# Interleaving the first two output groups in a pre-LayerNorm GNN kernel: new unit schedule, reordered start-up on every engine, split first rounding, one semaphore for the final stores

A Trainium2 kernel in raw Bass, reviewed for correctness before it was run.

## The reference

~~~python
import numpy as np
import jax
import jax.numpy as jnp
def _softmax(x, axis=-1):
    return jax.nn.softmax(x, axis=axis)
def _gelu(x):
    return jax.nn.gelu(x, approximate=True)
def _silu(x):
    return jax.nn.silu(x)
def _sigmoid(x):
    return jax.nn.sigmoid(x)
def _layernorm(x, axis=-1, eps=1e-05):
    m = jnp.mean(x, axis=axis, keepdims=True)
    v = jnp.var(x, axis=axis, keepdims=True)
    return (x - m) / jnp.sqrt(v + eps)
def _scatter_add(tgt, idx, src, axis=0):
    return tgt.at[idx].add(src)
def _segment_sum(src, seg, n):
    return jax.ops.segment_sum(src, seg, n)
kernel_name = 'mk_adj_preln_d1_adj_r2_21d00f'
def setup_inputs(seed: int=0):
    np.random.seed(seed)
    _w = jnp.asarray
    def _rec_inputs():
        import jax
        import jax.numpy as jnp
        _gk = jax.random.key(seed)
        x = -0.0002928 + 1 * jax.random.normal(jax.random.fold_in(_gk, 1), (4096, 256), jnp.float32)
        _a = jax.random.bernoulli(jax.random.fold_in(_gk, 2), 0.000488281, (4096, 4096))
        _a = jnp.logical_or(_a, jnp.swapaxes(_a, -1, -2))
        _a = jnp.logical_or(_a, jnp.eye(4096, dtype=bool))
        _af = _a.astype(jnp.float32)
        _af = _af * jax.random.uniform(jax.random.fold_in(_gk, 3), (4096, 4096), jnp.float32, 0.05, 1)
        adj = _af
        return (x, adj)
    x, adj = _rec_inputs()
    def _L0_gnn_setup():
        import jax, jax.numpy as jnp
        import numpy as np
        N_NODES = 4096
        DIM = 256
        key = jax.random.key(seed)
        k1, k2, k3, k4 = jax.random.split(key, 4)
        x = jax.random.normal(k1, (N_NODES, DIM), dtype=jnp.float32)
        adj = jax.random.uniform(k2, (N_NODES, N_NODES), dtype=jnp.float32)
        bound = 1.0 / np.sqrt(DIM)
        W = jax.random.uniform(k3, (DIM, DIM), minval=-bound, maxval=bound, dtype=jnp.float32)
        b = jax.random.uniform(k4, (DIM,), minval=-bound, maxval=bound, dtype=jnp.float32)
        return {'x': x, 'adj': adj, 'W': W, 'b': b}
    _L0_gnn_all = _L0_gnn_setup()
    _L0_gnn_in = {k: v for k, v in _L0_gnn_all.items() if k in ('W', 'b')}
    del _L0_gnn_all
    return {'x': x, 'adj': adj, 'L0_gnn_W': _L0_gnn_in['W'], 'L0_gnn_b': _L0_gnn_in['b']}
def reference(x, adj, L0_gnn_W, L0_gnn_b):
    import jax
    import jax.numpy as jnp
    def _L0_gnn_ref(x, adj, W, b):
        import jax, jax.numpy as jnp
        import numpy as np
        N_NODES = 4096
        DIM = 256
        agg = jnp.matmul(adj, x)
        out = jnp.matmul(agg, W.T) + b
        return jax.nn.relu(out)
    h = jnp.maximum(_layernorm(x, axis=-1), 0.0)
    x = x + _L0_gnn_ref(h, adj, L0_gnn_W, L0_gnn_b)
    return x
_drawn_inputs = setup_inputs
def setup_inputs(seed=0):
    import zlib
    import numpy as np
    out = dict(_drawn_inputs(seed))
    spreads = {}
    factors = {'L0_gnn_b': 2.722}
    for name, (base, spread) in spreads.items():
        noise = np.random.default_rng([zlib.crc32(name.encode()), seed]).standard_normal(out[name].shape)
        drawn = base * np.exp(spread * noise) if base else spread * noise
        out[name] = jnp.asarray(drawn.astype(out[name].dtype))
    for name, factor in factors.items():
        out[name] = (out[name] * factor).astype(out[name].dtype)
    return out
~~~

## The kernel before

This version passed the check below.

~~~python
import concourse.bass as bass
from concourse import mybir
from contextlib import ExitStack
P = 128
def bass_preln_gnn_residual(
    nc: bass.Bass,
    x: bass.AP,
    x_t: bass.AP,
    adj_t: bass.AP,
    w_t: bass.AP,
    b_cols: bass.AP,
    out_t: bass.AP,
):
    fp32 = mybir.dt.float32
    fp32r = mybir.dt.float32r
    ALU = mybir.AluOpType
    ACT = mybir.ActivationFunctionType
    N, D = x.shape
    TILES = N // P
    KB = D // P
    BANK = 512
    CHUNKS = 2
    GW = CHUNKS * BANK
    GROUPS = N // GW
    LAST = GROUPS - 1
    SUMS = KB * CHUNKS
    U = 4
    EPS = 1e-5
    WARM_UP = 10
    WARM_ON = 3
    EARLY = 2
    SPLIT_AT = 4
    OUT_AT = 8
    X_PIECES = [(t, t + 1) for t in range(4)] + [(t, t + 4) for t in range(4, TILES, 4)]
    x_v = x.rearrange("(p t) d -> p t d", t=TILES)
    adj_v = adj_t.rearrange("(p t) i -> p t i", t=TILES)
    xt_v = x_t.rearrange("(o p) i -> p o i", p=P)
    out_v = out_t.rearrange("(o p) i -> p o i", p=P)
    wt_v = w_t.rearrange("(k p) o -> p k o", p=P)
    ctx = ExitStack()
    with ctx:
        def sb(name, shape, dt=fp32):
            return ctx.enter_context(nc.sbuf_tensor(name, shape, dt))
        def sem(name):
            return ctx.enter_context(nc.semaphore(name))
        x_sb = sb("x_sb", [P, TILES, D])
        w_sb = sb("w_sb", [P, KB, D])
        w_hi = sb("w_hi", [P, KB, D], fp32r)
        w_lo = sb("w_lo", [P, KB, D], fp32r)
        centred = sb("centred", [P, U, D])
        h_sb = sb("h_sb", [P, TILES, 2, D], fp32r)
        adj_in = sb("adj_in", [P, U, GW])
        adj_hi = sb("adj_hi", [P, U, GW], fp32r)
        adj_lo = sb("adj_lo", [P, U, GW], fp32r)
        agg_hi = sb("agg_hi", [P, KB, GW], fp32r)
        agg_lo = sb("agg_lo", [P, KB, GW], fp32r)
        xt_sb = sb("xt_sb", [P, KB, GW])
        out_sb = sb("out_sb", [P, KB, GW])
        b_sb = sb("b_sb", [P, KB])
        minus_b = sb("minus_b", [P, KB])
        minus_half = sb("minus_half", [P, 1])
        eps_sb = sb("eps_sb", [P, 1])
        stats = sb("stats", [P, U, 6])
        mean_var = sb("mean_var", [P, U, 2])
        var_eps = sb("var_eps", [P, U])
        rstd = sb("rstd", [P, U])
        neg_mean = sb("neg_mean", [P, U])
        scratch = sb("scratch", [P, 1])
        banks = [ctx.enter_context(nc.psum_tensor(f"bank{i}", [P, BANK], fp32)) for i in range(2 * SUMS)]
        s_w = sem("w_landed")
        s_b = sem("b_landed")
        s_x = [sem(f"x_landed{i}") for i in range(len(X_PIECES))]
        s_adj = [sem(f"adj_landed{k}") for k in range(U)]
        s_early = [[sem(f"adj{t}_chunk{c}_landed") for c in range(CHUNKS)] for t in range(EARLY)]
        s_xt = sem("xt_landed")
        s_const = sem("constants_ready")
        s_whi = sem("w_hi_made")
        s_wlo = sem("w_lo_made")
        s_stats = sem("stats_made")
        s_mean = sem("mean_var_made")
        s_var = sem("var_eps_made")
        s_neg = sem("minus_mean_made")
        s_rstd = sem("rstd_made")
        s_centred = sem("centred_made")
        s_hhi = sem("h_hi_made")
        s_hlo = sem("h_lo_made")
        s_hi = sem("adj_hi_made")
        s_lo = sem("adj_lo_made")
        s_pe = sem("tiles_summed")
        s_chunk = sem("last_group_chunk_summed")
        s_ahi = sem("agg_hi_made")
        s_alo = sem("agg_lo_made")
        s_prod = sem("w_products_done")
        s_minus = sem("minus_b_made")
        s_xb = sem("x_plus_b_made")
        s_sum = sem("out_made")
        s_out = sem("out_stored")
        s_last = [sem(f"out_stored_last{i}") for i in range(SUMS + 1)]
        block = ctx.enter_context(nc.Block())
        def bank(g, block_, c):
            return banks[(g % 2) * SUMS + c * KB + block_]
        GROUP_BANKS = [(c, kb) for c in range(CHUNKS) for kb in range(KB)]
        def chunk(c):
            return slice(c * BANK, (c + 1) * BANK)
        def x_piece(t):
            return next(i for i, (a, b) in enumerate(X_PIECES) if a <= t < b)
        def made_chunk(t, c):
            return CHUNKS * t + c + 1
        def made_tile(n):
            return made_chunk(n, CHUNKS - 1) if n < EARLY else CHUNKS * EARLY + n - EARLY + 1
        def pieces(g):
            whole = [(c, o, 0, BANK) for c, o in GROUP_BANKS]
            if g < LAST:
                return whole
            c, o, _, _ = whole.pop()
            return whole + [(c, o, 0, BANK // 2), (c, o, BANK // 2, BANK)]
        def within(c, a, b):
            return slice(c * BANK + a, c * BANK + b)
        def product(g, c, o, a, b):
            return bank(g if a == 0 else g + 1, o, c)[:, a:b]
        def load_x(engine, i):
            a, b = X_PIECES[i]
            engine.dma_start(x_sb[:, a:b, :], x_v[:, a:b, :]).then_inc(s_x[i], 16)
        @block.sync
        def _(sp):
            def load_chunk(t, c):
                sp.dma_start(adj_in[:, t, chunk(c)], adj_v[:, t, chunk(c)]).then_inc(s_early[t][c], 16)
            def load_adj(n):
                g, t = divmod(n, TILES)
                if n >= U:
                    sp.wait_ge(s_hi, made_tile(n - U))
                    sp.wait_ge(s_lo, made_tile(n - U))
                sp.dma_start(adj_in[:, n % U, :], adj_v[:, t, g * GW:(g + 1) * GW]).then_inc(s_adj[n % U], 16)
            load_x(sp, 0)
            load_chunk(0, 0)
            load_chunk(0, 1)
            load_chunk(1, 0)
            load_chunk(1, 1)
            for n in range(EARLY, GROUPS * TILES):
                load_adj(n)
            sp.wait_ge(s_out, 16 * LAST)
            for i, (c, o, a, b) in enumerate(pieces(LAST)):
                sp.wait_ge(s_sum, LAST * SUMS + i + 1)
                at = LAST * GW + c * BANK
                sp.dma_start(out_v[:, o, at + a:at + b], out_sb[:, o, within(c, a, b)]).then_inc(s_last[i], 16)
            for s in s_last:
                sp.wait_ge(s, 16)
        @block.gpsimd
        def _(pool):
            for i in range(1, U):
                load_x(pool, i)
            nc.gpsimd.memset(minus_half[:], -0.5).then_inc(s_const, 1)
            nc.gpsimd.memset(eps_sb[:], EPS).then_inc(s_const, 1)
            pool.wait_ge(s_const, 2)
            def root(t):
                k = t % U
                if t > 0:
                    pool.wait_ge(s_mean, t + 1)
                    nc.gpsimd.tensor_tensor(var_eps[:, k:k + 1], mean_var[:, k, 1:2], eps_sb[:],
                                            ALU.add).then_inc(s_var, 1)
                pool.wait_ge(s_var, t + 1)
                if t >= U:
                    pool.wait_ge(s_hlo, t - U + 1)
                nc.gpsimd.tensor_tensor(rstd[:, k:k + 1], var_eps[:, k:k + 1], minus_half[:],
                                        ALU.pow).then_inc(s_rstd, 1)
            for t in range(TILES):
                root(t)
                if t == 0:
                    load_x(pool, U)
                i = t // U + U + 1
                if t % U == 2 and i < len(X_PIECES):
                    load_x(pool, i)
                if t == 7:
                    pool.dma_start(w_sb[:], wt_v).then_inc(s_w, 16)
                    pool.dma_start(b_sb[:], b_cols).then_inc(s_b, 16)
            pool.dma_start(xt_sb[:], xt_v[:, :, 0:GW]).then_inc(s_xt, 16)
            for g in range(LAST):
                pool.wait_ge(s_sum, (g + 1) * SUMS)
                pool.dma_start(out_v[:, :, g * GW:(g + 1) * GW], out_sb[:]).then_inc(s_out, 16)
                pool.dma_start(xt_sb[:], xt_v[:, :, (g + 1) * GW:(g + 2) * GW]).then_inc(s_xt, 16)
        @block.vector
        def _(dve):
            def adj_rest(n):
                k = n % U
                dve.wait_ge(s_hi, made_tile(n))
                nc.vector.tensor_tensor(adj_lo[:, k, :], adj_in[:, k, :], adj_hi[:, k, :].bitcast(fp32),
                                        ALU.subtract).then_inc(s_lo, 1)
            def early_rest(t, c):
                dve.wait_ge(s_hi, made_chunk(t, c))
                nc.vector.tensor_tensor(adj_lo[:, t, chunk(c)], adj_in[:, t, chunk(c)],
                                        adj_hi[:, t, chunk(c)].bitcast(fp32), ALU.subtract).then_inc(s_lo, 1)
            def moments(t):
                k = t % U
                dve.wait_ge(s_x[x_piece(t)], 16)
                nc.vector.bn_stats(stats[:, k, :], x_sb[:, t, :]).then_inc(s_stats, 1)
                dve.wait_ge(s_stats, t + 1)
                if t >= U:
                    dve.wait_ge(s_var, t - U + 1)
                nc.vector.bn_aggr(mean_var[:, k, :], stats[:, k, :]).then_inc(s_mean, 1)
            def first_var_eps():
                dve.wait_ge(s_mean, 1)
                nc.vector.tensor_scalar(var_eps[:, 0:1], mean_var[:, 0, 1:2], EPS, None, ALU.add
                                        ).then_inc(s_var, 1)
            def centre_first():
                dve.wait_ge(s_mean, 1)
                nc.vector.tensor_scalar(centred[:, 0, :], x_sb[:, 0, :], mean_var[:, 0, 0:1],
                                        mean_var[:, 0, 0:1], ALU.max, ALU.subtract).then_inc(s_centred, 1)
            def minus_mean(t):
                k = t % U
                dve.wait_ge(s_mean, t + 1)
                if t > U:
                    dve.wait_ge(s_centred, t - U + 1)
                nc.vector.tensor_scalar(neg_mean[:, k:k + 1], mean_var[:, k, 0:1], -1.0, None, ALU.mult
                                        ).then_inc(s_neg, 1)
            def h_rest(t):
                k = t % U
                dve.wait_ge(s_hhi, t + 1)
                nc.vector.scalar_tensor_tensor(out=h_sb[:, t, 1, :], in0=centred[:, k, :],
                                               scalar=rstd[:, k:k + 1],
                                               in1=h_sb[:, t, 0, :].bitcast(fp32),
                                               op0=ALU.mult, op1=ALU.subtract).then_inc(s_hlo, 1)
            moments(0)
            first_var_eps()
            centre_first()
            h_rest(0)
            moments(1)
            minus_mean(1)
            early_rest(0, 0)
            early_rest(0, 1)
            moments(2)
            minus_mean(2)
            h_rest(1)
            early_rest(1, 0)
            early_rest(1, 1)
            moments(3)
            minus_mean(3)
            adj_rest(2)
            h_rest(2)
            for t in range(3, TILES):
                if t + 1 < TILES:
                    moments(t + 1)
                    minus_mean(t + 1)
                adj_rest(t)
                h_rest(t)
            dve.wait_ge(s_b, 16)
            nc.vector.tensor_scalar(minus_b[:], b_sb[:], -1.0, None, ALU.mult).then_inc(s_minus, 1)
            dve.wait_ge(s_minus, 1)
            dve.wait_ge(s_whi, 1)
            nc.vector.tensor_tensor(w_lo[:], w_sb[:], w_hi[:].bitcast(fp32), ALU.subtract).then_inc(s_wlo, 1)
            def sums_rest(g):
                for i, (c, kb) in enumerate(GROUP_BANKS):
                    dve.wait_ge(s_ahi, g * SUMS + i + 1)
                    nc.vector.tensor_tensor(agg_lo[:, kb, chunk(c)], bank(g, kb, c)[:],
                                            agg_hi[:, kb, chunk(c)].bitcast(fp32),
                                            ALU.subtract).then_inc(s_alo, 1)
            def make_out(g):
                dve.wait_ge(s_xb, (g + 1) * SUMS)
                if g >= 1:
                    dve.wait_ge(s_out, 16 * g)
                for i, (c, o, a, b) in enumerate(pieces(g)):
                    cols = within(c, a, b)
                    dve.wait_ge(s_prod, g * SUMS + i + 1)
                    nc.vector.scalar_tensor_tensor(out=out_sb[:, o, cols], in0=product(g, c, o, a, b),
                                                   scalar=minus_b[:, o:o + 1], in1=xt_sb[:, o, cols],
                                                   op0=ALU.max, op1=ALU.add).then_inc(s_sum, 1)
            for g in range(1, GROUPS):
                for t in range(TILES):
                    if t == SPLIT_AT:
                        sums_rest(g - 1)
                    if t == OUT_AT:
                        make_out(g - 1)
                    adj_rest(g * TILES + t)
            sums_rest(LAST)
            make_out(LAST)
        @block.scalar
        def _(act):
            def adj_rounded(n):
                k = n % U
                act.wait_ge(s_adj[k], 16 * (n // U + (k >= EARLY)))
                if n >= U:
                    act.wait_ge(s_pe, n - U + 1)
                nc.scalar.activation(adj_hi[:, k, :], adj_in[:, k, :], ACT.Copy).then_inc(s_hi, 1)
            def early_rounded(t, c):
                act.wait_ge(s_early[t][c], 16)
                nc.scalar.activation(adj_hi[:, t, chunk(c)], adj_in[:, t, chunk(c)], ACT.Copy).then_inc(s_hi, 1)
            def h_rounded(t):
                k = t % U
                act.wait_ge(s_rstd, t + 1)
                act.wait_ge(s_centred, t + 1)
                nc.scalar.activation(h_sb[:, t, 0, :], centred[:, k, :], ACT.Copy,
                                     scale=rstd[:, k:k + 1]).then_inc(s_hhi, 1)
            def centre(t):
                k = t % U
                act.wait_ge(s_x[x_piece(t)], 16)
                act.wait_ge(s_neg, t)
                if t >= U:
                    act.wait_ge(s_hlo, t - U + 1)
                nc.scalar.activation(centred[:, k, :], x_sb[:, t, :], ACT.Relu, bias=neg_mean[:, k:k + 1]
                                     ).then_inc(s_centred, 1)
            nc.scalar.activation(scratch[:], nc.const_aps.tensor(1.0, [P, 1], fp32), ACT.Copy)
            h_rounded(0)
            early_rounded(0, 0)
            early_rounded(0, 1)
            centre(1)
            early_rounded(1, 0)
            h_rounded(1)
            early_rounded(1, 1)
            for t in range(EARLY, TILES):
                centre(t)
                adj_rounded(t)
                h_rounded(t)
            act.wait_ge(s_w, 16)
            nc.scalar.activation(w_hi[:], w_sb[:], ACT.Copy).then_inc(s_whi, 1)
            def sums_rounded(g):
                if g >= 1:
                    act.wait_ge(s_prod, g * SUMS)
                if g < LAST:
                    act.wait_ge(s_pe, (g + 1) * TILES)
                for i, (c, kb) in enumerate(GROUP_BANKS):
                    if g == LAST:
                        act.wait_ge(s_chunk, c + 1)
                    nc.scalar.activation(agg_hi[:, kb, chunk(c)], bank(g, kb, c)[:], ACT.Copy
                                         ).then_inc(s_ahi, 1)
            def add_bias(g):
                act.wait_ge(s_xt, 16 * (g + 1))
                for c, o in GROUP_BANKS:
                    nc.scalar.activation(xt_sb[:, o, chunk(c)], xt_sb[:, o, chunk(c)],
                                         ACT.Identity, bias=b_sb[:, o:o + 1]).then_inc(s_xb, 1)
            act.wait_ge(s_b, 16)
            for g in range(1, GROUPS):
                for t in range(TILES):
                    if t == SPLIT_AT:
                        sums_rounded(g - 1)
                    if t == OUT_AT:
                        add_bias(g - 1)
                    adj_rounded(g * TILES + t)
            add_bias(LAST)
            sums_rounded(LAST)
        @block.tensor
        def _(pe):
            PASSES = ((0, 0), (0, 1), (1, 0))
            adj_parts = (adj_hi, adj_lo)
            def add_up(g, t, chunks, hp, ap):
                n = g * TILES + t
                for kb in range(KB):
                    for c in chunks:
                        last = nc.tensor.matmul(bank(g, kb, c)[:], h_sb[:, t, hp, kb * P:(kb + 1) * P],
                                                adj_parts[ap][:, n % U, chunk(c)],
                                                start=(t == 0 and (hp, ap) == (0, 0)),
                                                stop=(hp == 1), skip_group_check=True)
                return last
            def early_tile(t):
                pe.wait_ge(s_hhi, t + 1)
                for c in range(CHUNKS):
                    pe.wait_ge(s_hi, made_chunk(t, c))
                    add_up(0, t, [c], 0, 0)
                    if c == 0:
                        pe.wait_ge(s_hlo, t + 1)
                    add_up(0, t, [c], 1, 0)
                for c in range(CHUNKS):
                    pe.wait_ge(s_lo, made_chunk(t, c))
                    last = add_up(0, t, [c], 0, 1)
                last.then_inc(s_pe, 1)
            def sum_tile(g, t, chunks, arrived):
                n = g * TILES + t
                for hp, ap in PASSES:
                    if not arrived:
                        if (hp, ap) == (0, 0):
                            if g == 0:
                                pe.wait_ge(s_hhi, n + 1)
                            pe.wait_ge(s_hi, made_tile(n))
                        elif ap == 1:
                            pe.wait_ge(s_lo, made_tile(n))
                        elif g == 0:
                            pe.wait_ge(s_hlo, n + 1)
                    last = add_up(g, t, chunks, hp, ap)
                return last
            def w_product(g):
                for c, o, a, b in pieces(g):
                    pe.wait_ge(s_alo, g * SUMS + (c + 1) * KB)
                    if a > 0:
                        pe.wait_ge(s_sum, g * SUMS)
                    for kb in range(KB):
                        for wp, ap in PASSES:
                            last = nc.tensor.matmul(product(g, c, o, a, b),
                                                    (w_hi, w_lo)[wp][:, kb, o * P:(o + 1) * P],
                                                    (agg_hi, agg_lo)[ap][:, kb, within(c, a, b)],
                                                    start=(kb == 0 and (wp, ap) == (0, 0)),
                                                    stop=(kb == KB - 1 and wp == 1))
                    last.then_inc(s_prod, 1)
            ones_cols = nc.const_aps.tensor(1.0, [P, P], mybir.dt.bfloat16)
            ones_row = nc.const_aps.tensor(1.0, [P, BANK], mybir.dt.bfloat16)
            def warm_up(times, columns):
                for _ in range(times):
                    nc.tensor.matmul(bank(1, 0, 0)[:, 0:columns], ones_cols, ones_row[:, 0:columns],
                                     start=True, stop=True)
            warm_up(WARM_UP, BANK)
            pe.wait_ge(s_early[0][0], 16)
            warm_up(WARM_ON, BANK // 2)
            for t in range(EARLY):
                early_tile(t)
            for t in range(EARLY, TILES):
                sum_tile(0, t, range(CHUNKS), False).then_inc(s_pe, 1)
            pe.wait_ge(s_wlo, 1)
            for g in range(1, GROUPS):
                if g >= 2:
                    pe.wait_ge(s_sum, (g - 1) * SUMS)
                for t in range(TILES if g < LAST else TILES - U):
                    if t == SPLIT_AT:
                        w_product(g - 1)
                    sum_tile(g, t, range(CHUNKS), False).then_inc(s_pe, 1)
            for c in range(CHUNKS):
                for t in range(TILES - U, TILES):
                    last = sum_tile(LAST, t, [c], c > 0)
                last.then_inc(s_chunk, 1)
            w_product(LAST)
def kernel(x, adj, L0_gnn_W, L0_gnn_b):
    import numpy as np
    import concourse.bacc as bacc
    from concourse.bass_utils import run_bass_kernel_spmd
    x, adj, w, b = (np.asarray(a) for a in (x, adj, L0_gnn_W, L0_gnn_b))
    nodes, features = x.shape
    arrays = {
        "x_dram": np.ascontiguousarray(x),
        "x_t_dram": np.ascontiguousarray(x.T),
        "adj_t_dram": np.ascontiguousarray(adj.T),
        "w_t_dram": np.ascontiguousarray(w.T),
        "b_cols_dram": np.ascontiguousarray(b.reshape(features // P, P).T),
    }
    nc = bacc.Bacc("TRN2", target_bir_lowering=False, num_devices=1)
    args = [nc.dram_tensor(name, a.shape, mybir.dt.from_np(a.dtype), kind="ExternalInput").ap()
            for name, a in arrays.items()]
    out_t = nc.dram_tensor("out_t_dram", (features, nodes), mybir.dt.float32, kind="ExternalOutput").ap()
    bass_preln_gnn_residual(nc, *args, out_t)
    r = run_bass_kernel_spmd(nc, [arrays], core_ids=[0])
    return np.ascontiguousarray(r.results[0]["out_t_dram"].T)
~~~

## The change

The old kernel walked the adjacency group by group, so the start was paced by how fast the LayerNorm tiles could be made. The new version walks a list `UNITS` that alternates groups 0 and 1 over the first 24 row tiles, giving each h tile twice the matmul work, and finishes the two groups one after the other. VectorE rounds the first adjacency chunk in two halves so that TensorE can start sooner. The x loads and the per-engine start-up order are rearranged to match, and the last stores share one semaphore.

~~~diff
--- before.py
+++ after.py
@@ -18,20 +18,25 @@
     N, D = x.shape
     TILES = N // P
     KB = D // P
     BANK = 512
+    HALF = BANK // 2
     CHUNKS = 2
     GW = CHUNKS * BANK
     GROUPS = N // GW
     LAST = GROUPS - 1
     SUMS = KB * CHUNKS
     U = 4
     EPS = 1e-5
     WARM_UP = 10
-    WARM_ON = 3
+    WARM_ON = 2
     EARLY = 2
+    LAG = 8
     SPLIT_AT = 4
     OUT_AT = 8
+    UNITS = [(g, t) for t in range(TILES - LAG) for g in range(2)]
+    UNITS += [(g, t) for g in range(2) for t in range(TILES - LAG, TILES)]
+    UNITS += [(g, t) for g in range(2, GROUPS) for t in range(TILES)]
     X_PIECES = [(t, t + 1) for t in range(4)] + [(t, t + 4) for t in range(4, TILES, 4)]
     x_v = x.rearrange("(p t) d -> p t d", t=TILES)
     adj_v = adj_t.rearrange("(p t) i -> p t i", t=TILES)
     xt_v = x_t.rearrange("(o p) i -> p o i", p=P)
@@ -83,8 +88,9 @@
         s_rstd = sem("rstd_made")
         s_centred = sem("centred_made")
         s_hhi = sem("h_hi_made")
         s_hlo = sem("h_lo_made")
+        s_quarter = sem("first_adj_quarter_made")
         s_hi = sem("adj_hi_made")
         s_lo = sem("adj_lo_made")
         s_pe = sem("tiles_summed")
         s_chunk = sem("last_group_chunk_summed")
@@ -94,20 +100,24 @@
         s_minus = sem("minus_b_made")
         s_xb = sem("x_plus_b_made")
         s_sum = sem("out_made")
         s_out = sem("out_stored")
-        s_last = [sem(f"out_stored_last{i}") for i in range(SUMS + 1)]
+        s_last = sem("last_group_stored")
         block = ctx.enter_context(nc.Block())
         def bank(g, block_, c):
             return banks[(g % 2) * SUMS + c * KB + block_]
         GROUP_BANKS = [(c, kb) for c in range(CHUNKS) for kb in range(KB)]
         def chunk(c):
             return slice(c * BANK, (c + 1) * BANK)
         def x_piece(t):
             return next(i for i, (a, b) in enumerate(X_PIECES) if a <= t < b)
-        def made_chunk(t, c):
-            return CHUNKS * t + c + 1
-        def made_tile(n):
+        def end_of(g):
+            return max(n for n, u in enumerate(UNITS) if u[0] == g) + 1
+        SPLIT = {end_of(g) + SPLIT_AT: g for g in range(LAST)}
+        OUT = {end_of(g) + OUT_AT: g for g in range(LAST)}
+        def made_chunk(n, c):
+            return CHUNKS * n + c + 1
+        def made_unit(n):
             return made_chunk(n, CHUNKS - 1) if n < EARLY else CHUNKS * EARLY + n - EARLY + 1
         def pieces(g):
             whole = [(c, o, 0, BANK) for c, o in GROUP_BANKS]
             if g < LAST:
@@ -122,34 +132,34 @@
             a, b = X_PIECES[i]
             engine.dma_start(x_sb[:, a:b, :], x_v[:, a:b, :]).then_inc(s_x[i], 16)
         @block.sync
         def _(sp):
-            def load_chunk(t, c):
-                sp.dma_start(adj_in[:, t, chunk(c)], adj_v[:, t, chunk(c)]).then_inc(s_early[t][c], 16)
+            def load_chunk(n, c):
+                g, t = UNITS[n]
+                at = g * GW + c * BANK
+                sp.dma_start(adj_in[:, n, chunk(c)], adj_v[:, t, at:at + BANK]).then_inc(s_early[n][c], 16)
             def load_adj(n):
-                g, t = divmod(n, TILES)
+                g, t = UNITS[n]
                 if n >= U:
-                    sp.wait_ge(s_hi, made_tile(n - U))
-                    sp.wait_ge(s_lo, made_tile(n - U))
+                    sp.wait_ge(s_hi, made_unit(n - U))
+                    sp.wait_ge(s_lo, made_unit(n - U))
                 sp.dma_start(adj_in[:, n % U, :], adj_v[:, t, g * GW:(g + 1) * GW]).then_inc(s_adj[n % U], 16)
             load_x(sp, 0)
             load_chunk(0, 0)
             load_chunk(0, 1)
             load_chunk(1, 0)
             load_chunk(1, 1)
-            for n in range(EARLY, GROUPS * TILES):
+            for n in range(EARLY, len(UNITS)):
                 load_adj(n)
             sp.wait_ge(s_out, 16 * LAST)
             for i, (c, o, a, b) in enumerate(pieces(LAST)):
                 sp.wait_ge(s_sum, LAST * SUMS + i + 1)
                 at = LAST * GW + c * BANK
-                sp.dma_start(out_v[:, o, at + a:at + b], out_sb[:, o, within(c, a, b)]).then_inc(s_last[i], 16)
-            for s in s_last:
-                sp.wait_ge(s, 16)
+                sp.dma_start(out_v[:, o, at + a:at + b], out_sb[:, o, within(c, a, b)]).then_inc(s_last, 16)
+            sp.wait_ge(s_last, 16 * len(pieces(LAST)))
         @block.gpsimd
         def _(pool):
-            for i in range(1, U):
-                load_x(pool, i)
+            load_x(pool, 1)
             nc.gpsimd.memset(minus_half[:], -0.5).then_inc(s_const, 1)
             nc.gpsimd.memset(eps_sb[:], EPS).then_inc(s_const, 1)
             pool.wait_ge(s_const, 2)
             def root(t):
@@ -165,9 +175,10 @@
                                         ALU.pow).then_inc(s_rstd, 1)
             for t in range(TILES):
                 root(t)
                 if t == 0:
-                    load_x(pool, U)
+                    for i in range(2, U + 1):
+                        load_x(pool, i)
                 i = t // U + U + 1
                 if t % U == 2 and i < len(X_PIECES):
                     load_x(pool, i)
                 if t == 7:
@@ -181,15 +192,19 @@
         @block.vector
         def _(dve):
             def adj_rest(n):
                 k = n % U
-                dve.wait_ge(s_hi, made_tile(n))
+                dve.wait_ge(s_hi, made_unit(n))
                 nc.vector.tensor_tensor(adj_lo[:, k, :], adj_in[:, k, :], adj_hi[:, k, :].bitcast(fp32),
                                         ALU.subtract).then_inc(s_lo, 1)
-            def early_rest(t, c):
-                dve.wait_ge(s_hi, made_chunk(t, c))
-                nc.vector.tensor_tensor(adj_lo[:, t, chunk(c)], adj_in[:, t, chunk(c)],
-                                        adj_hi[:, t, chunk(c)].bitcast(fp32), ALU.subtract).then_inc(s_lo, 1)
+            def first_rounded():
+                dve.wait_ge(s_early[0][0], 16)
+                nc.vector.tensor_copy(adj_hi[:, 0, 0:HALF], adj_in[:, 0, 0:HALF]).then_inc(s_quarter, 1)
+                nc.vector.tensor_copy(adj_hi[:, 0, HALF:BANK], adj_in[:, 0, HALF:BANK]).then_inc(s_hi, 1)
+            def early_rest(n, c):
+                dve.wait_ge(s_hi, made_chunk(n, c))
+                nc.vector.tensor_tensor(adj_lo[:, n, chunk(c)], adj_in[:, n, chunk(c)],
+                                        adj_hi[:, n, chunk(c)].bitcast(fp32), ALU.subtract).then_inc(s_lo, 1)
             def moments(t):
                 k = t % U
                 dve.wait_ge(s_x[x_piece(t)], 16)
                 nc.vector.bn_stats(stats[:, k, :], x_sb[:, t, :]).then_inc(s_stats, 1)
@@ -221,28 +236,22 @@
                                                op0=ALU.mult, op1=ALU.subtract).then_inc(s_hlo, 1)
             moments(0)
             first_var_eps()
             centre_first()
+            first_rounded()
             h_rest(0)
+            early_rest(0, 0)
+            early_rest(0, 1)
             moments(1)
             minus_mean(1)
-            early_rest(0, 0)
-            early_rest(0, 1)
-            moments(2)
-            minus_mean(2)
-            h_rest(1)
             early_rest(1, 0)
             early_rest(1, 1)
-            moments(3)
-            minus_mean(3)
-            adj_rest(2)
-            h_rest(2)
-            for t in range(3, TILES):
-                if t + 1 < TILES:
-                    moments(t + 1)
-                    minus_mean(t + 1)
-                adj_rest(t)
-                h_rest(t)
+            for n in range(EARLY, TILES + 1):
+                adj_rest(n)
+                h_rest(n - 1)
+                if n < TILES:
+                    moments(n)
+                    minus_mean(n)
             dve.wait_ge(s_b, 16)
             nc.vector.tensor_scalar(minus_b[:], b_sb[:], -1.0, None, ALU.mult).then_inc(s_minus, 1)
             dve.wait_ge(s_minus, 1)
             dve.wait_ge(s_whi, 1)
@@ -262,15 +271,14 @@
                     dve.wait_ge(s_prod, g * SUMS + i + 1)
                     nc.vector.scalar_tensor_tensor(out=out_sb[:, o, cols], in0=product(g, c, o, a, b),
                                                    scalar=minus_b[:, o:o + 1], in1=xt_sb[:, o, cols],
                                                    op0=ALU.max, op1=ALU.add).then_inc(s_sum, 1)
-            for g in range(1, GROUPS):
-                for t in range(TILES):
-                    if t == SPLIT_AT:
-                        sums_rest(g - 1)
-                    if t == OUT_AT:
-                        make_out(g - 1)
-                    adj_rest(g * TILES + t)
+            for n in range(TILES + 1, len(UNITS)):
+                if n in SPLIT:
+                    sums_rest(SPLIT[n])
+                if n in OUT:
+                    make_out(OUT[n])
+                adj_rest(n)
             sums_rest(LAST)
             make_out(LAST)
         @block.scalar
         def _(act):
@@ -279,11 +287,11 @@
                 act.wait_ge(s_adj[k], 16 * (n // U + (k >= EARLY)))
                 if n >= U:
                     act.wait_ge(s_pe, n - U + 1)
                 nc.scalar.activation(adj_hi[:, k, :], adj_in[:, k, :], ACT.Copy).then_inc(s_hi, 1)
-            def early_rounded(t, c):
-                act.wait_ge(s_early[t][c], 16)
-                nc.scalar.activation(adj_hi[:, t, chunk(c)], adj_in[:, t, chunk(c)], ACT.Copy).then_inc(s_hi, 1)
+            def early_rounded(n, c):
+                act.wait_ge(s_early[n][c], 16)
+                nc.scalar.activation(adj_hi[:, n, chunk(c)], adj_in[:, n, chunk(c)], ACT.Copy).then_inc(s_hi, 1)
             def h_rounded(t):
                 k = t % U
                 act.wait_ge(s_rstd, t + 1)
                 act.wait_ge(s_centred, t + 1)
@@ -298,25 +306,25 @@
                 nc.scalar.activation(centred[:, k, :], x_sb[:, t, :], ACT.Relu, bias=neg_mean[:, k:k + 1]
                                      ).then_inc(s_centred, 1)
             nc.scalar.activation(scratch[:], nc.const_aps.tensor(1.0, [P, 1], fp32), ACT.Copy)
             h_rounded(0)
-            early_rounded(0, 0)
+            act.wait_ge(s_hi, 1)
             early_rounded(0, 1)
+            early_rounded(1, 0)
             centre(1)
-            early_rounded(1, 0)
-            h_rounded(1)
             early_rounded(1, 1)
-            for t in range(EARLY, TILES):
-                centre(t)
-                adj_rounded(t)
-                h_rounded(t)
+            for n in range(EARLY, TILES + 1):
+                adj_rounded(n)
+                if n > EARLY:
+                    centre(n - 1)
+                h_rounded(n - 1)
             act.wait_ge(s_w, 16)
             nc.scalar.activation(w_hi[:], w_sb[:], ACT.Copy).then_inc(s_whi, 1)
             def sums_rounded(g):
                 if g >= 1:
                     act.wait_ge(s_prod, g * SUMS)
                 if g < LAST:
-                    act.wait_ge(s_pe, (g + 1) * TILES)
+                    act.wait_ge(s_pe, end_of(g))
                 for i, (c, kb) in enumerate(GROUP_BANKS):
                     if g == LAST:
                         act.wait_ge(s_chunk, c + 1)
                     nc.scalar.activation(agg_hi[:, kb, chunk(c)], bank(g, kb, c)[:], ACT.Copy
@@ -326,55 +334,66 @@
                 for c, o in GROUP_BANKS:
                     nc.scalar.activation(xt_sb[:, o, chunk(c)], xt_sb[:, o, chunk(c)],
                                          ACT.Identity, bias=b_sb[:, o:o + 1]).then_inc(s_xb, 1)
             act.wait_ge(s_b, 16)
-            for g in range(1, GROUPS):
-                for t in range(TILES):
-                    if t == SPLIT_AT:
-                        sums_rounded(g - 1)
-                    if t == OUT_AT:
-                        add_bias(g - 1)
-                    adj_rounded(g * TILES + t)
+            for n in range(TILES + 1, len(UNITS)):
+                if n in SPLIT:
+                    sums_rounded(SPLIT[n])
+                if n in OUT:
+                    add_bias(OUT[n])
+                adj_rounded(n)
             add_bias(LAST)
             sums_rounded(LAST)
         @block.tensor
         def _(pe):
             PASSES = ((0, 0), (0, 1), (1, 0))
             adj_parts = (adj_hi, adj_lo)
-            def add_up(g, t, chunks, hp, ap):
-                n = g * TILES + t
+            def add_up(n, chunks, hp, ap):
+                g, t = UNITS[n]
                 for kb in range(KB):
                     for c in chunks:
                         last = nc.tensor.matmul(bank(g, kb, c)[:], h_sb[:, t, hp, kb * P:(kb + 1) * P],
                                                 adj_parts[ap][:, n % U, chunk(c)],
                                                 start=(t == 0 and (hp, ap) == (0, 0)),
                                                 stop=(hp == 1), skip_group_check=True)
                 return last
-            def early_tile(t):
-                pe.wait_ge(s_hhi, t + 1)
-                for c in range(CHUNKS):
-                    pe.wait_ge(s_hi, made_chunk(t, c))
-                    add_up(0, t, [c], 0, 0)
-                    if c == 0:
-                        pe.wait_ge(s_hlo, t + 1)
-                    add_up(0, t, [c], 1, 0)
-                for c in range(CHUNKS):
-                    pe.wait_ge(s_lo, made_chunk(t, c))
-                    last = add_up(0, t, [c], 0, 1)
-                last.then_inc(s_pe, 1)
-            def sum_tile(g, t, chunks, arrived):
-                n = g * TILES + t
+            def first_sums(cols):
+                for kb in range(KB):
+                    nc.tensor.matmul(bank(0, kb, 0)[:, cols], h_sb[:, 0, 0, kb * P:(kb + 1) * P],
+                                     adj_hi[:, 0, cols], start=(cols.start == 0), stop=False,
+                                     skip_group_check=True)
+            def early_unit(n):
+                pe.wait_ge(s_hhi, 1)
+                if n == 0:
+                    pe.wait_ge(s_quarter, 1)
+                    first_sums(slice(0, HALF))
+                    pe.wait_ge(s_hi, 1)
+                    first_sums(slice(HALF, BANK))
+                else:
+                    pe.wait_ge(s_hi, made_chunk(n, 0))
+                    add_up(n, [0], 0, 0)
+                pe.wait_ge(s_hlo, 1)
+                add_up(n, [0], 1, 0)
+                pe.wait_ge(s_hi, made_chunk(n, 1))
+                add_up(n, [1], 0, 0)
+                pe.wait_ge(s_lo, made_chunk(n, 0))
+                add_up(n, [0], 0, 1)
+                add_up(n, [1], 1, 0)
+                pe.wait_ge(s_lo, made_chunk(n, 1))
+                add_up(n, [1], 0, 1).then_inc(s_pe, 1)
+            def sum_unit(n, chunks, arrived):
+                g, t = UNITS[n]
                 for hp, ap in PASSES:
                     if not arrived:
                         if (hp, ap) == (0, 0):
                             if g == 0:
-                                pe.wait_ge(s_hhi, n + 1)
-                            pe.wait_ge(s_hi, made_tile(n))
+                                pe.wait_ge(s_hhi, t + 1)
+                            pe.wait_ge(s_hi, made_unit(n))
                         elif ap == 1:
-                            pe.wait_ge(s_lo, made_tile(n))
+                            pe.wait_ge(s_lo, made_unit(n))
                         elif g == 0:
-                            pe.wait_ge(s_hlo, n + 1)
-                    last = add_up(g, t, chunks, hp, ap)
+                            pe.wait_ge(s_hlo, t + 1)
+                    last = add_up(n, chunks, hp, ap)
                 return last
             def w_product(g):
                 for c, o, a, b in pieces(g):
                     pe.wait_ge(s_alo, g * SUMS + (c + 1) * KB)
@@ -396,23 +415,21 @@
                                      start=True, stop=True)
             warm_up(WARM_UP, BANK)
             pe.wait_ge(s_early[0][0], 16)
             warm_up(WARM_ON, BANK // 2)
-            for t in range(EARLY):
-                early_tile(t)
-            for t in range(EARLY, TILES):
-                sum_tile(0, t, range(CHUNKS), False).then_inc(s_pe, 1)
-            pe.wait_ge(s_wlo, 1)
-            for g in range(1, GROUPS):
-                if g >= 2:
+            for n in range(EARLY):
+                early_unit(n)
+            for n in range(EARLY, len(UNITS) - U):
+                g, t = UNITS[n]
+                if g >= 2 and t == 0:
                     pe.wait_ge(s_sum, (g - 1) * SUMS)
-                for t in range(TILES if g < LAST else TILES - U):
-                    if t == SPLIT_AT:
-                        w_product(g - 1)
-                    sum_tile(g, t, range(CHUNKS), False).then_inc(s_pe, 1)
+                if n in SPLIT:
+                    pe.wait_ge(s_wlo, 1)
+                    w_product(SPLIT[n])
+                sum_unit(n, range(CHUNKS), False).then_inc(s_pe, 1)
             for c in range(CHUNKS):
-                for t in range(TILES - U, TILES):
-                    last = sum_tile(LAST, t, [c], c > 0)
+                for n in range(len(UNITS) - U, len(UNITS)):
+                    last = sum_unit(n, [c], c > 0)
                 last.then_inc(s_chunk, 1)
             w_product(LAST)
 def kernel(x, adj, L0_gnn_W, L0_gnn_b):
     import numpy as np
~~~

## The check

The check is the build for the chip, then a run in the instruction-level simulator with its race detector on. The run must end, and the outputs must be finite and agree with the reference within bounds. The ways it can end:

A. it passes
B. a data race: two accesses to the same memory (SBUF, PSUM or DRAM) that nothing orders, a PSUM bank conflict among them
C. a semaphore race: a wait that different increments can meet, or an increment or clear that is not ordered with a wait and can change what the wait sees
D. deadlock or hang: instructions wait on each other for ever, whether the build finds the cycle, the simulator stops, or the run times out
E. NaN or inf turns up in an output or on the way
F. wrong values: finite, but they differ from the reference by more than the check allows
G. a read of memory that was never written or still holds another tile's data, or an access out of bounds
H. the build refuses the kernel: no space, an operand or instruction that the hardware rules do not allow, or a check of the builder such as low-precision accumulation
I. the chip stops the program with an error

## The review, before the run

**Schedule numbers.** `UNITS` has 48 + 16 + 64 = 128 entries, equal to `GROUPS * TILES`. `end_of` gives 56, 64, 96, so `SPLIT` is {60:0, 68:1, 100:2} and `OUT` is {64:0, 72:1, 104:2}. Every key lies inside the ranges of VectorE and ScalarE (33..127). The `SPLIT` keys also lie inside TensorE's 2..123.

**PSUM banks.** Groups 0 and 1 are now open together, in banks 0–3 and 4–7.
- `sums_rounded(0)` waits for `s_pe` >= 56. Units 56–63 write only banks 4–7, so ScalarE and VectorE read banks 0–3 undisturbed.
- `w_product(0)` overwrites banks 0–3 only after `s_alo`.
- Group 2 takes those banks at n=64 behind `pe.wait_ge(s_sum, (g - 1) * SUMS)`, which is 4. Group 3 waits for 8 at n=96.
- The warm-up writes bank 4. Unit 1 then opens that bank with start on the same engine.

**Split first matmul.** `first_sums` sets start only for columns 0:256. By the Trainium skill's PSUM page, start clears the written bits of the whole 2 KiB bank, so the second half overwrites without start. Setting start on both halves would also have worked here. Chunk 1 gets its own start through `add_up(n, [1], 0, 0)`.

**`s_hi`, now raised by two engines.** VectorE raises it to 1. ScalarE waits `act.wait_ge(s_hi, 1)` before its first increment, giving 2, 3, 4 and then one per unit. `made_unit(2)` is 5, which agrees. No wait can be met by the wrong increment. `s_var` and `s_centred` already used this hand-over.

**`adj_hi[:, 0]` and `adj_in[:, 0]`.** TensorE waits on both `s_quarter` and `s_hi`. `early_rest(0, 0)` reads both halves after waiting only on `s_hi`. The first copy precedes the second in VectorE's FIFO, so its completion is implied. The reload of `adj_in` slot 0 waits for `s_hi` >= 2 and `s_lo` >= 2, which follow both copies and all the subtractions.

**Slot reuse.** `adj_rounded(n)` waits for `s_pe` >= n-3. TensorE gives 124 increments and the largest wait, at n=127, is 124. `adj_lo` follows transitively through `s_hi`. For `s_adj`, n=4 expects 16 and n=6 expects 32, which agree with the loads.

**h tiles.** In `sum_unit` only g==0 units wait on `s_hhi` and `s_hlo`, but (0,t) precedes (1,t) everywhere in `UNITS`. The waits use t+1, not n+1. `early_unit(1)` is (1,0), so it correctly waits for 1.

**Deadlock.**
- ScalarE's trip n is `adj_rounded(n)`, `centre(n-1)`, `h_rounded(n-1)`. `centre(n-1)` needs `minus_mean(n-1)`, which ends VectorE's trip n-1 and depends on nothing later on ScalarE than trip n-1.
- `adj_rounded(n)` needs unit n-4, hence h tile at most (n-4)//2, while h is already made through n-2.
- `early_rounded(1, 1)` sits behind `centre(1)`, which needs `s_neg` 1. VectorE makes that before it asks for `s_hi` 4.
- x pieces 2–4 load after `root(0)`, which needs only piece 0. Pieces 5–10 load at t=2, 6, …, 22, ahead of tiles 8–28.
- At n=64, `make_out(0)` needs `w_product(0)`, issued on TensorE at n=60. No cycle appears.

**Small normalisation buffers.** `centred`, `rstd`, `var_eps`, `mean_var` and `neg_mean` keep their four-slot waits. The new order only moves writes later relative to their readers.

**Final stores.** Five DMAs share `s_last`, and the only wait is 16 * 5 = 80. That value needs every increment, so completions from different transfers cannot satisfy it early.

**Numerics.** The VectorE copy writes the same fp32r tile that ScalarE wrote before. `adj_lo` is the remainder against whatever was stored, so hi + lo stays consistent. Tile shapes and total SBUF are unchanged.

**Least trusted place.** `first_rounded`: a second writer of `adj_hi`, a shared `s_hi`, and reliance on in-order VectorE completion for the first half. The shared `s_last` comes next.

Chances: A 88%, B 4%, C 3%, D 1%, E 1%, F 1%, G 1%, H 1%, I 0%.

Forecast: A

## The result

The version passed the check. It also gave the right result on a Trainium2 chip.

## Why

The version before the change passed, and this one passed and gave the right result on a chip. No variant with a line left out was run, so the slips below are reasoning from the code.

**Two groups open at once.** `bank` places group 0 in banks 0–3 and group 1 in banks 4–7, so their sums never share a bank. Unit (0,31) has index 48 + 7 = 55, so `end_of(0)` is 56. ScalarE's `act.wait_ge(s_pe, end_of(g))` therefore holds until group 0 is complete, and the units still to come before n=64 write only banks 4–7. The old `(g + 1) * TILES` is met after 32 units, when group 0 holds only row tiles 0–15. By itself it would no longer protect the reading. At n=60 it would have done no harm, because `adj_rounded(59)`, which stands ahead of `sums_rounded(0)` on ScalarE, already waits for `s_pe` >= 56. With a `SPLIT_AT` below `U` that earlier wait would fall short of 56, and ScalarE could read banks that TensorE still had to write.

**Taking the banks over.** Group 2 reuses banks 0–3 from n=64 behind `pe.wait_ge(s_sum, (g - 1) * SUMS)`, which is 4 and means that `make_out(0)` is done. Group 3 waits for 8 in the same way.

**The split first sum.** `first_sums` passes `start=(cols.start == 0)`. By the Trainium skill's PSUM page, the first matmul's start clears the written bits of the whole bank, so the second half finds its bits clear and overwrites. A start on both halves would clear the first half's bits again. The following `add_up(n, [0], 1, 0)` has start false, so it would replace columns 0:256 of both chunk-0 banks and lose the first tile's main product there. That variant was not run.

**One counter raised by two engines.** VectorE's second copy raises `s_hi` to 1, and ScalarE runs `act.wait_ge(s_hi, 1)` before it adds to it. Without that wait, `early_rounded(0, 1)` could supply the 1, and TensorE could read `adj_hi[:, 0, 256:512]` before it was written. TensorE's use of the first half is guarded separately by `pe.wait_ge(s_quarter, 1)`. VectorE's `early_rest(0, 0)` waits only on the second copy and relies on the two copies finishing in order.

**Unit number against row tile.** The adjacency waits count units, with `made_unit(n)`, while the h waits count row tiles, with `pe.wait_ge(s_hhi, t + 1)`. Keeping `n + 1` would have made unit (0,16), at n=32, wait for 33, and only 32 h tiles are ever made. Group 1 needs no h wait because (0,t) precedes (1,t) in `UNITS` on the same engine.

**Start-up order.** In ScalarE's code `centre(1)` stands before `early_rounded(1, 1)`. In VectorE's code `minus_mean(1)` stands before `early_rest(1, 1)`. ScalarE waits for `minus_mean(1)`, which needs nothing later on ScalarE, and then VectorE waits for `early_rounded(1, 1)`. Swapping the two calls on VectorE would close a cycle: each engine would wait for a call that stands behind the other's wait.

**Slot reuse.** `act.wait_ge(s_pe, n - U + 1)` counts in `UNITS` order, the order in which TensorE runs the units. The largest wait is 124, and TensorE gives exactly 124 increments outside the final chunked units.

**Final stores.** Five stores add 16 each to `s_last`, and the only wait is for 80, which needs every increment. A wait for a lower value would not have told which store had landed.

The evidence does not settle how much margin the timing has, nor whether the change made the kernel faster.

## On a chip

A simulator pass leaves open whether the silicon clears the whole bank's written bits on the first half's start, and whether both VectorE copies have landed when only the second is waited for. The first rests on the whole-bank clearing described above; for the second, the Trainium skill's "VectorE: DVE Perf Modes" page says that one intervening VectorE operation or a semaphore removes the stale read. The chip gave the right result, but how many runs stand behind that is not shown.

## The review in hindsight

The forecast was right. What decided it was working out `UNITS`, `end_of`, `SPLIT` and `OUT` as numbers, then checking the reading of group 0's banks and the bank reuse against them, together with the call-by-call order of ScalarE and VectorE at start-up.

There is one real flaw. The review says "Setting start on both halves would also have worked here." That assumes nothing is added afterwards to the first half. `early_unit` shows otherwise: `add_up(n, [0], 1, 0)` follows with start false over the whole bank, so a second start would have cleared the bits of columns 0:256 and turned that addition into an overwrite. The sentence just before it states the clearing rule correctly but does not apply it to the first half. The code as written does not depend on the false remark, so the forecast was unaffected.

## What to carry to other kernels

When a loop nest is replaced by a list of units, sort every wait by what it counts: units in list order, or row tiles. Recompute the end of each group from the list, because the group's banks are all complete only then. When one engine takes over the first increment of another's counter, look for a wait that fixes their order. When a first matmul is split by columns inside one PSUM bank, check that no later piece carries the start while sums are still to be added to an earlier piece's columns.
